# A change to a kernel

A Trainium2 kernel in raw Bass. Each change is traced through the code before it is run; then its result is given, and at the end why.

## The inputs

From the reference program:

~~~python
kernel_name = 'mk_xattn_ffn_d1_seqx_r8_b68cb5'
~~~

The reference program's inputs, by name, type and shape:

~~~text
x: float32 [8, 256, 128]
ctx_1024: float32 [8, 256, 128]
L0_xattn_W_Q: float32 [128, 128]
L0_xattn_W_K: float32 [128, 128]
L0_xattn_W_V: float32 [128, 128]
L0_xattn_W_O: float32 [128, 128]
L0_ffn_Wr: float32 [128, 8]
L0_ffn_br: float32 [8]
L0_ffn_W1: float32 [8, 128, 256]
L0_ffn_b1: float32 [8, 256]
L0_ffn_W2: float32 [8, 256, 128]
L0_ffn_b2: float32 [8, 128]
~~~

## The kernel

This version passes the check below. Parts that the changes do not touch are left out, as marked.

~~~python
from contextlib import ExitStack
import concourse.bass as bass
from concourse import mybir
F32 = mybir.dt.float32
F32R = mybir.dt.float32r
U32 = mybir.dt.uint32
ALU = mybir.AluOpType
ACT = mybir.ActivationFunctionType
AX = mybir.AxisListType
P = 128
EPS = 1e-5
def build(nc, x, ctx_t, w_attn, wr, br, w1, b1_t, w2, b2, out):
    B, S, D = x.shape
    H, DH = 8, D // 8
    E, HID = w1.shape[0], w1.shape[2]
    TT = S // P
    HC = HID // P
    PAIRS = H // 2
    UNITS = TT * TT
    HQ = H * P
    BANK = 512
    SCALE = float(DH) ** -0.5
    assert D == P and S == 256 and UNITS == 4
    with ExitStack() as stack:
        def sb(name, shape, dt=F32):
            return stack.enter_context(nc.sbuf_tensor(name, shape, dt))
        def ps(name, shape, dt=F32):
            return stack.enter_context(nc.psum_tensor(name, shape, dt))
        def sem(name):
            return stack.enter_context(nc.semaphore(name))
        ident = sb("ident", [P, P])
# ... lines 32 to 42 left out
        wr_parts = sb("wr_parts", [P, 2, E], F32R)
# ... lines 44 to 54 left out
        k_parts = sb("k_parts", [P, 2, S], F32R)
        k_stack = sb("k_stack", [P, PAIRS, S], F32R)
        q_stack = sb("q_stack", [P, PAIRS, 2, S], F32R)
        v_pad = sb("v_pad", [P, TT, H, 32])
        q_scratch = nc.dram_tensor("q_scratch", (P, 2, S), F32, kind="Internal").ap()
        k_scratch = nc.dram_tensor("k_scratch", (2, P, 2, S), F32, kind="Internal").ap()
        shift_m = sb("shift_m", [P, 2, P], F32R)
# ... lines 62 to 73 left out
        ln2_var = sb("ln2_var", [P, TT])
        ln2_rstd = sb("ln2_rstd", [P, TT])
        x1n = sb("x1n", [P, TT, D])
        x1T_hi = sb("x1T_hi", [P, S], F32R)
        x1T_lo = sb("x1T_lo", [P, S], F32R)
        logits_lo = sb("logits_lo", [P, TT, E])
        logits = sb("logits", [P, TT, E])
        top8 = sb("top8", [P, TT, 8])
# ... lines 82 to 88 left out
        chosen_exp = sb("chosen_exp", [P, TT, E])
        gate_sum = sb("gate_sum", [P, TT])
        gate_rcp = sb("gate_rcp", [P, TT])
        gates = sb("gates", [P, TT, E])
        gatesT = sb("gatesT", [E, S])
        hT = sb("hT", [P, 2, HC, S])
        acc = sb("acc", [P, TT, D])
# ... lines 96 to 99 left out
        misc_ps = ps("misc_ps", [P, BANK])
# ... lines 101 to 109 left out
        q_done, q_hi_made, q_lo_made, q_spilled = (
            sem("q_done"), sem("q_hi_made"), sem("q_lo_made"), sem("q_spilled"))
        k_done, k_hi_made, k_lo_made, k_spilled = (
            sem("k_done"), sem("k_hi_made"), sem("k_lo_made"), sem("k_spilled"))
        k_spilled2, k_stack_in, q_stack_in = sem("k_spilled2"), sem("k_stack_in"), sem("q_stack_in")
        v_done, v_taken = sem("v_done"), sem("v_taken")
# ... lines 116 to 120 left out
        av_done, heads_taken, wo_done, x1_made = (
            sem("av_done"), sem("heads_taken"), sem("wo_done"), sem("x1_made"))
        ln2_step, ln2_var_made, ln2_rstd_made, x1n_made = (
            sem("ln2_step"), sem("ln2_var_made"), sem("ln2_rstd_made"), sem("x1n_made"))
        x1T_done, x1T_hi_made, x1T_lo_made = sem("x1T_done"), sem("x1T_hi_made"), sem("x1T_lo_made")
        router_done, logits_made, router_step, rel_made, rel_exp_made, gates_made = (
            sem("router_done"), sem("logits_made"), sem("router_step"), sem("rel_made"),
            sem("rel_exp_made"), sem("gates_made"))
        gatesT_done, gatesT_taken, b2_done, b2_added = (
            sem("gatesT_done"), sem("gatesT_taken"), sem("b2_done"), sem("b2_added"))
        h_done, relu_made, y_done, gated, stored = (
            sem("h_done"), sem("relu_made"), sem("y_done"), sem("gated"), sem("stored"))
        ROUTER_STEPS = 9
        SUMS_BY_PE = UNITS - 1
        B2_AFTER = 1
        def wait(eng, semaphore, n):
            if not (isinstance(n, int) and n <= 0):
                eng.wait_ge(semaphore, n)
        def pipeline(eng, step):
            step(0, True, True, False, False)
            step(1, True, True, True, False)
            with eng.Fori(2, B - 1) as i:
                step(i, True, True, True, True)
            step(B - 1, True, False, True, True)
            step(B, False, False, True, True)
            step(B + 1, False, False, False, True)
        OLD = 3
        SLOTS = E
        def expert_up_at(slot, new, old):
            if slot < OLD:
                return (2, E - OLD + slot) if old else None
            return (1, slot - OLD) if new else None
# ... lines 153 to 156 left out
        def first_sum_ps(u):
            return (y_ps[:, 0, 0:P], y_ps[:, 1, 0:P], h_ps[:, 0:P])[u - 1]
        def two_banks(i):
            return isinstance(i, int) and i >= B
        def hidden(i, e):
            return score_ps[:, 0, 0:HC * S] if two_banks(i) and e % 2 else h_ps[:]
# ... lines 163 to 165 left out
            def load_tokens(b):
                wait(sp, xn_made, b)
                sp.dma_start(x_ln[:], x[b].rearrange("(t p) d -> p t d", p=P)).then_inc(x_ln_in, 16)
# ... lines 169 to 201 left out
            def step(i, attend, prepare, new, old):
                if prepare and new:
                    load_tokens(i + 1)
                    load_context(i + 1)
                if attend:
                    load_residual(i)
                if prepare and not new:
                    sp.dma_start(w1_sb[:], w1.rearrange("e d h -> d e h")).then_inc(w1_in, 16)
                if prepare:
                    spill_k(i + 1)
                    load_k_stack(i + 1)
                    spill_q(i + 1)
                    load_q_stack(i + 1)
                if prepare and not new:
                    sp.dma_start(w2_sb[:], w2.rearrange("e (c p) d -> p (e c) d", p=P)).then_inc(w2_in, 16)
                if old:
                    store(i - 2)
# ... lines 219 to 232 left out
            sp.wait_ge(stored, 16 * (B + 1))
        @block.tensor
        def _(pe):
            def transpose_tokens(b1, b2):
                if b1 is not None:
                    pe.wait_ge(xn_made, b1 + 1)
                    pe.wait_ge(k_hi_made, b1 + 1)
                    pe.wait_ge(k_lo_made, b1 + 1)
                if b2 is not None:
                    pe.wait_ge(x1n_made, b2 + 1)
                if b1 is not None:
                    for t in range(TT):
                        mm = nc.tensor.transpose(misc_ps[:, t * P:(t + 1) * P], xn[:, t, :], ident[:])
                    mm.then_inc(xnT_done, 1)
                if b2 is not None:
                    for t in range(TT):
                        mm = nc.tensor.transpose(misc_ps[:, S + t * P:S + (t + 1) * P], x1n[:, t, :], ident[:])
                    mm.then_inc(x1T_done, 1)
            def project_q(b):
                pe.wait_ge(xnT_taken, b + 1)
                nc.tensor.matmul(misc_ps[:, 0:S], w_qkvo[:, 0, :], xnT[:], start=True, stop=True).then_inc(q_done, 1)
            def project_k(b):
                pe.wait_ge(ctx_in, 16 * (b + 1))
                wait(pe, v_taken, b)
                wait(pe, heads_taken, b - 1)
                nc.tensor.matmul(misc_ps[:, S:2 * S], w_qkvo[:, 1, :], ctxT_in[:], start=True, stop=True).then_inc(k_done, 1)
            def project_v(b):
                for t in range(TT):
                    mm = nc.tensor.matmul(misc_ps[:, S + t * P:S + (t + 1) * P], ctxT_in[:, t * P:(t + 1) * P],
                                          w_qkvo[:, 2, :], start=True, stop=True)
                mm.then_inc(v_done, 1)
            def scores(b, u):
                n, kt, qt = UNITS * b + u, u // TT, u % TT
                if u == 0:
                    pe.wait_ge(k_stack_in, 32 * (b + 1))
                    pe.wait_ge(q_stack_in, 64 * (b + 1))
                wait(pe, exp_made, n - 1)
                for j in range(PAIRS):
                    mm = nc.tensor.matmul(
                        score_ps[:, u % 2, 2 * j * P:(2 * j + 2) * P], k_stack[:, j, kt * P:(kt + 1) * P],
                        q_stack[:, j, :, qt * P:(qt + 1) * P], start=(j % 2 == 0), stop=True,
                        skip_group_check=True)
                mm.then_inc(scores_done, 1)
            def subtract_max(b, u):
                pe.wait_ge(max_made, UNITS * b + u + 1)
                m4 = shift_m[:, u % 2, :].unsqueeze(1).to_broadcast([P, BANK // P, P])
                for half in range(2):
                    mm = nc.tensor.matmul(score_ps[:, u % 2, half * BANK:(half + 1) * BANK], neg_ident[:], m4,
                                          start=False, stop=True, skip_group_check=True)
                    if u == UNITS - 2 and half == 0:
                        mm.then_inc(stacks_free, 16)
                mm.then_inc(shifted, 1)
            def wait_for_b2_or_q(i, prepare, new):
                if new:
                    pe.wait_ge(b2_added, i)
                elif prepare:
                    pe.wait_ge(q_hi_made, i + 2)
                    pe.wait_ge(q_lo_made, i + 2)
            def attend_values(b):
                pe.wait_ge(attn0_made, b + 1)
                pe.wait_ge(attn_made, (UNITS - 1) * (b + 1))
                pe.wait_ge(v_taken, b + 1)
                for odd in range(2):
                    for kt in range(TT):
                        for g in range(PAIRS):
                            h = 2 * g + odd
                            mm = nc.tensor.matmul(misc_ps[32 * g:32 * g + 32, 0:S], v_pad[:, kt, h, :],
                                                  attn[:, kt, h, :], start=(odd == 0 and kt == 0),
                                                  stop=(odd == 1 and kt == TT - 1))
                mm.then_inc(av_done, 1)
            def project_out(b, attend):
                pe.wait_ge(heads_taken, b + 1)
                if attend:
                    pe.wait_ge(v_taken, b + 2)
                for t in range(TT):
                    mm = nc.tensor.matmul(misc_ps[:, t * P:(t + 1) * P], headsT[:, t * P:(t + 1) * P],
                                          w_qkvo[:, 3, :], start=True, stop=True)
                mm.then_inc(wo_done, 1)
            def route(b):
                if isinstance(b, int) and b == 0:
                    pe.wait_ge(wr_hi_made, 1)
                    pe.wait_ge(wr_lo_made, 1)
                for t in range(TT):
                    at = S + 2 * t * E
                    nc.tensor.matmul(misc_ps[:, at:at + 2 * E], x1T_hi[:, t * P:(t + 1) * P],
                                     wr_parts[:].rearrange("p k e -> p (k e)"), start=True, stop=True,
                                     skip_group_check=True)
                    mm = nc.tensor.matmul(misc_ps[:, at:at + E], x1T_lo[:, t * P:(t + 1) * P], wr_parts[:, 0, :],
                                          start=False, stop=True, skip_group_check=True)
                mm.then_inc(router_done, 1)
            def project_q_and_route(b1, b2):
                if b2 is not None:
                    pe.wait_ge(x1T_hi_made, b2 + 1)
                    pe.wait_ge(x1T_lo_made, b2 + 1)
                if b1 is not None:
                    project_q(b1)
                if b2 is not None:
                    route(b2)
            def transpose_gates(b, prepare):
                pe.wait_ge(gates_made, b + 1)
                if prepare:
                    pe.wait_ge(q_hi_made, b + 3)
                    pe.wait_ge(q_lo_made, b + 3)
                for t in range(TT):
                    mm = nc.tensor.transpose(misc_ps[0:E, t * P:(t + 1) * P], gates[:, t, :], ident[:])
                mm.then_inc(gatesT_done, 1)
            def gated_b2(b):
                pe.wait_ge(gatesT_taken, b + 1)
                for t in range(TT):
                    mm = nc.tensor.matmul(misc_ps[:, t * P:(t + 1) * P], gatesT[:, t * P:(t + 1) * P], b2_sb[:],
                                          start=True, stop=True)
                mm.then_inc(b2_done, 1)
            def expert_up(i, b, e):
                n = E * b + e
                if e == 0:
                    pe.wait_ge(x1T_hi_made, b + 1)
                    pe.wait_ge(x1T_lo_made, b + 1)
                if e == 0 and isinstance(b, int) and b == 0:
                    pe.wait_ge(w1_hi_made, 2)
# ... lines 352 to 355 left out
                else:
                    wait(pe, relu_made, n)
                for c in range(HC):
                    for k, (w, xt) in enumerate(((w1_lo, x1T_hi), (w1_hi, x1T_lo), (w1_hi, x1T_hi))):
                        mm = nc.tensor.matmul(hidden(i, e)[:, c * S:(c + 1) * S], w[:, e, c * P:(c + 1) * P], xt[:],
                                              start=(k == 0), stop=(k == 2))
                mm.then_inc(h_done, 1)
            def expert_down(b, e):
                n = E * b + e
                if e == 0 and isinstance(b, int) and b == 0:
                    pe.wait_ge(w2_in, 16)
                pe.wait_ge(relu_made, n + 1)
                wait(pe, gated, n - 1)
                for t in range(TT):
                    for c in range(HC):
                        mm = nc.tensor.matmul(y_ps[:, e % 2, t * D:(t + 1) * D], hT[:, e % 2, c, t * P:(t + 1) * P],
                                              w2_sb[:, e * HC + c, :], start=(c == 0), stop=(c == HC - 1))
                mm.then_inc(y_done, 1)
            def up(i, slot, new, old):
                if at := expert_up_at(slot, new, old):
                    expert_up(i, i - at[0], at[1])
            def down(i, slot, new, old):
                if at := expert_down_at(slot, new, old):
                    expert_down(i - at[0], at[1])
            def head_sum(b, u):
                n = UNITS * b + u
                pe.wait_ge(exp_made, n + 1)
                pe.wait_ge(sum_made, n)
                for h in range(H):
                    mm = nc.tensor.matmul(first_sum_ps(u), ident[:], e_sb[:, u, h * P:(h + 1) * P],
                                          start=(h == 0), stop=(h == H - 1))
                mm.then_inc(sum_made, 1)
            def first_step():
                project_k(1)
                subtract_max(0, 0)
                subtract_max(0, 1)
                transpose_tokens(1, None)
                scores(0, 2)
                project_q_and_route(1, None)
                scores(0, 3)
                subtract_max(0, 2)
                head_sum(0, 1)
                subtract_max(0, 3)
                head_sum(0, 2)
                wait_for_b2_or_q(0, True, False)
                project_v(1)
                head_sum(0, 3)
                attend_values(0)
                scores(1, 0)
                scores(1, 1)
            def step(i, attend, prepare, new, old):
                if prepare and not new:
                    first_step()
                    return
                f = i - 1 if new else None
                coming = i + 1 if prepare else None
                up(i, 0, new, old)
                if prepare:
                    project_k(i + 1)
                if new:
                    project_out(f, attend)
                if attend:
                    subtract_max(i, 0)
                down(i, 0, new, old)
                up(i, 1, new, old)
                if attend:
                    scores(i, 2)
                    subtract_max(i, 1)
                down(i, 1, new, old)
                up(i, 2, new, old)
                if attend:
                    scores(i, 3)
                transpose_tokens(coming, f)
                down(i, 2, new, old)
                if attend:
                    subtract_max(i, 2)
                project_q_and_route(coming, f)
                up(i, 3, new, old)
                if attend:
                    subtract_max(i, 3)
                down(i, 3, new, old)
                up(i, 4, new, old)
                down(i, 4, new, old)
                up(i, 5, new, old)
                if new:
                    transpose_gates(f, prepare)
                down(i, 5, new, old)
                up(i, 6, new, old)
                if new:
                    gated_b2(f)
                down(i, 6, new, old)
                up(i, 7, new, old)
                if prepare:
                    scores(i + 1, 0)
                wait_for_b2_or_q(i, prepare, new)
                if prepare:
                    project_v(i + 1)
                down(i, 7, new, old)
                if attend:
                    attend_values(i)
                if prepare:
                    scores(i + 1, 1)
            pe.wait_ge(ident_made, 1)
            pe.wait_ge(wq_in, 16)
            project_k(0)
            transpose_tokens(0, None)
            project_q(0)
            pe.wait_ge(q_hi_made, 1)
            pe.wait_ge(q_lo_made, 1)
            project_v(0)
            scores(0, 0)
            scores(0, 1)
            pe.wait_ge(neg_ident_made, 1)
# ... lines 469 to 471 left out
        def _(act):
            def take(dst, src, done, b, made):
                act.wait_ge(done, b + 1)
                nc.scalar.activation(dst, src, ACT.Copy).then_inc(made, 1)
# ... lines 476 to 480 left out
            def take_q_hi(b, new):
                if new:
                    act.wait_ge(router_done, b - 1)
                wait(act, q_spilled, 16 * b)
                take(q_parts[:, 0, :], misc_ps[:, 0:S], q_done, b, q_hi_made)
            def take_k_hi(b, new):
                if new:
                    act.wait_ge(x1_made, b - 1)
                wait(act, k_spilled, 16 * b)
                take(k_parts[:, 0, :], misc_ps[:, S:2 * S], k_done, b, k_hi_made)
            def take_v(b):
                wait(act, av_done, b)
                if isinstance(b, int) and b == 0:
                    act.wait_ge(v_zeroed, 1)
                dst = v_pad[:].rearrange("p k (j o) (a d) -> p (k j) (o a) d", o=2, d=DH)[:, :, 0:4:3, :]
                take(dst, misc_ps[:, S:2 * S].rearrange("p (n o d) -> p n o d", o=2, d=DH), v_done, b, v_taken)
            def exponentiate(b, u):
                n = UNITS * b + u
                act.wait_ge(shifted, n + 1)
                if u == 0:
                    wait(act, attn0_made, b)
                else:
                    wait(act, attn_made, (UNITS - 1) * (b - 1) + u)
                nc.scalar.activation(e_sb[:, u, :], score_ps[:, u % 2, :], ACT.Exp, scale=SCALE).then_inc(exp_made, 1)
            def invert_sum(b, u):
                n = UNITS * b + u
                act.wait_ge(sum_made, n + 1)
                src = first_sum_ps(u) if isinstance(b, int) and b == 0 and u > 0 else e_sum[:, u, :]
                nc.scalar.activation(log_sum[:, u, :], src, ACT.Ln).then_inc(log_made, 1)
                act.wait_ge(log_made, n + 1)
                nc.scalar.activation(e_rcp[:, u, :], log_sum[:, u, :], ACT.Exp, scale=-1.0).then_inc(rcp_made, 1)
            def take_heads(b):
                wait(act, wo_done, b)
                take(headsT[:], misc_ps[:, 0:S], av_done, b, heads_taken)
            def take_x1T_hi(b):
                wait(act, h_done, E * b)
                take(x1T_hi[:], misc_ps[:, S:2 * S], x1T_done, b, x1T_hi_made)
            def router_exp(b):
                act.wait_ge(rel_made, b + 1)
                nc.scalar.activation(rel_exp[:], rel[:], ACT.Exp).then_inc(rel_exp_made, 1)
            def take_gatesT(b):
                wait(act, b2_done, b)
                take(gatesT[:], misc_ps[0:E, 0:S], gatesT_done, b, gatesT_taken)
            def relu(i, b, e):
# ... lines 525 to 531 left out
            def relu_at(i, slot, new, old):
                if up := expert_up_at(slot, new, old):
                    relu(i, i - up[0], up[1])
            def first_step():
                take_k_hi(1, False)
                exponentiate(0, 0)
                exponentiate(0, 1)
                take_xnT(1, False)
                exponentiate(0, 2)
                take_q_hi(1, False)
                invert_sum(0, 0)
                exponentiate(0, 3)
                invert_sum(0, 1)
                invert_sum(0, 2)
                invert_sum(0, 3)
                split_w1()
                take_heads(0)
                take_v(1)
            def step(i, attend, prepare, new, old):
                if prepare and not new:
                    first_step()
                    return
                f = i - 1
                relu_at(i, 0, new, old)
                if attend:
                    exponentiate(i, 0)
                relu_at(i, 1, new, old)
                if prepare:
                    take_k_hi(i + 1, new)
                if attend:
                    exponentiate(i, 1)
                if prepare:
                    take_xnT(i + 1, new)
                if new:
                    take_x1T_hi(f)
                relu_at(i, 2, new, old)
                if attend:
                    exponentiate(i, 2)
                if prepare:
                    take_q_hi(i + 1, new)
                relu_at(i, 3, new, old)
                if attend:
                    exponentiate(i, 3)
                if new:
                    router_exp(f)
                relu_at(i, 4, new, old)
                if attend:
                    invert_sum(i, 0)
                    invert_sum(i, 1)
                relu_at(i, 5, new, old)
                if new:
                    take_gatesT(f)
                if attend:
                    invert_sum(i, 2)
                relu_at(i, 6, new, old)
                if attend:
                    invert_sum(i, 3)
                relu_at(i, 7, new, old)
                if prepare:
                    take_v(i + 1)
                if attend:
                    take_heads(i)
            def split_w1():
                act.wait_ge(w1_in, 16)
                for half in range(0, E, E // 2):
                    nc.scalar.activation(w1_hi[:, half:half + E // 2, :], w1_sb[:, half:half + E // 2, :],
                                         ACT.Copy).then_inc(w1_hi_made, 1)
# ... lines 599 to 606 left out
        def _(dve):
# ... lines 608 to 611 left out
            def norm_vars(b1, b2):
                if b1 is not None:
                    dve.wait_ge(ln1_step, 2 * b1 + 1)
                if b2 is not None:
                    dve.wait_ge(x1_made, b2 + 1)
                    norm_stats(x1, ln2_stats, ln2_step)
                if b1 is not None:
                    for t in range(TT):
                        op = nc.vector.bn_aggr(ln1_mv[:, t, :], ln1_stats[:, t, :])
                    op.then_inc(ln1_step, 1)
                    dve.wait_ge(ln1_step, 2 * b1 + 2)
                    if b2 is not None:
                        dve.wait_ge(ln2_step, 2 * b2 + 1)
                    nc.vector.tensor_scalar(ln1_var[:], ln1_mv[:, :, 1], EPS, None, ALU.add).then_inc(ln1_var_made, 1)
                if b2 is not None:
                    if b1 is None:
                        dve.wait_ge(ln2_step, 2 * b2 + 1)
                    for t in range(TT):
                        op = nc.vector.bn_aggr(ln2_mv[:, t, :], ln2_stats[:, t, :])
                    op.then_inc(ln2_step, 1)
                    dve.wait_ge(ln2_step, 2 * b2 + 2)
                    nc.vector.tensor_scalar(ln2_var[:], ln2_mv[:, :, 1], EPS, None, ALU.add).then_inc(ln2_var_made, 1)
# ... lines 634 to 636 left out
            def add_residual(b):
                dve.wait_ge(wo_done, b + 1)
                dve.wait_ge(x_res_in, 16 * (b + 1))
                wait(dve, gated, E * b - E + 1)
                nc.vector.tensor_tensor(x1[:].rearrange("p t d -> p (t d)"), misc_ps[:, 0:S],
                                        x_res[:].rearrange("p t d -> p (t d)"), ALU.add).then_inc(x1_made, 1)
            def ln2_end(b):
                dve.wait_ge(ln2_rstd_made, b + 1)
                wait(dve, x1T_done, b)
                for t in range(TT):
                    op = nc.vector.tensor_scalar(x1n[:, t, :], x1[:, t, :], ln2_mv[:, t, 0:1], ln2_rstd[:, t:t + 1],
                                                 ALU.subtract, ALU.mult)
                op.then_inc(x1n_made, 1)
            def low_part(dst, half, hi, hi_made, b, made):
                dve.wait_ge(hi_made, b + 1)
                nc.vector.tensor_tensor(dst, misc_ps[:, half * S:(half + 1) * S], hi.bitcast(F32), ALU.subtract).then_inc(made, 1)
            def q_lo(b):
                low_part(q_parts[:, 1, :], 0, q_parts[:, 0, :], q_hi_made, b, q_lo_made)
            def k_lo(b):
                low_part(k_parts[:, 1, :], 1, k_parts[:, 0, :], k_hi_made, b, k_lo_made)
            def x1T_low(b):
                wait(dve, h_done, E * b)
                low_part(x1T_lo[:], 1, x1T_hi[:], x1T_hi_made, b, x1T_lo_made)
            def head_max(b, u):
                dve.wait_ge(scores_done, UNITS * b + u + 1)
                nc.vector.tensor_reduce(shift_m[:, u % 2, :], score_ps[:, u % 2, :].rearrange("p (h q) -> p q h", h=H),
                                        AX.X, ALU.max).then_inc(max_made, 1)
            def normalize(b, u):
                kt, qt = u // TT, u % TT
                dve.wait_ge(rcp_made, UNITS * b + u + 1)
                if u == 1:
                    wait(dve, av_done, b)
                nc.vector.tensor_tensor(attn[:, kt, :, qt * P:(qt + 1) * P],
                                        e_sb[:, u, :].rearrange("p (h q) -> p h q", h=H),
                                        e_rcp[:, u, :].unsqueeze(1).to_broadcast([P, H, P]),
                                        ALU.mult).then_inc(attn_made, 1)
            def take_logits(b, prepare):
                dve.wait_ge(router_done, b + 1)
                if prepare:
                    dve.wait_ge(q_hi_made, b + 3)
                parts = misc_ps[:, S:S + 2 * TT * E].rearrange("p (t k e) -> p t k e", k=2, e=E)
                nc.vector.tensor_tensor(logits_lo[:], parts[:, :, 1, :], br_sb[:].unsqueeze(1).to_broadcast([P, TT, E]),
                                        ALU.add).then_inc(logits_lo_made, 1)
                dve.wait_ge(logits_lo_made, b + 1)
                nc.vector.tensor_tensor(logits[:], parts[:, :, 0, :], logits_lo[:], ALU.add).then_inc(logits_made, 1)
            def choose_experts(b):
                at = ROUTER_STEPS * b
                for t in range(TT):
                    op = nc.vector.max(top8[:, t, :], logits[:, t, :])
                op.then_inc(router_step, 1)
                dve.wait_ge(router_step, at + 1)
                nc.vector.tensor_tensor(rel[:], logits[:], top8[:, :, 0:1].to_broadcast([P, TT, E]),
                                        ALU.subtract).then_inc(rel_made, 1)
                for t in range(TT):
                    op = nc.vector.max_index(top8_at[:, t, :], top8[:, t, :], logits[:, t, :])
                op.then_inc(router_step, 1)
                dve.wait_ge(router_step, at + 2)
                nc.vector.tensor_copy(top8_at_f[:], top8_at[:]).then_inc(router_step, 1)
                dve.wait_ge(router_step, at + 3)
                for n, place in enumerate((first, second)):
                    nc.vector.tensor_tensor(place[:], iota8[:].unsqueeze(1).to_broadcast([P, TT, E]),
                                            top8_at_f[:, :, n:n + 1].to_broadcast([P, TT, E]),
                                            ALU.is_equal).then_inc(router_step, 1)
                dve.wait_ge(router_step, at + 5)
                nc.vector.tensor_tensor(chosen[:], first[:], second[:], ALU.add).then_inc(router_step, 1)
            def make_gates(b):
                at = ROUTER_STEPS * b
                dve.wait_ge(rel_exp_made, b + 1)
                dve.wait_ge(router_step, at + 6)
                nc.vector.tensor_tensor(chosen_exp[:], rel_exp[:], chosen[:], ALU.mult).then_inc(router_step, 1)
                dve.wait_ge(router_step, at + 7)
                nc.vector.tensor_reduce(gate_sum[:], chosen_exp[:], AX.X, ALU.add).then_inc(router_step, 1)
                dve.wait_ge(router_step, at + 8)
                nc.vector.reciprocal(gate_rcp[:], gate_sum[:]).then_inc(router_step, 1)
                dve.wait_ge(router_step, at + 9)
                nc.vector.tensor_tensor(gates[:], chosen_exp[:], gate_rcp[:].unsqueeze(2).to_broadcast([P, TT, E]),
                                        ALU.mult).then_inc(gates_made, 1)
            def add_expert(b, e):
                n = E * b + e
                dve.wait_ge(y_done, n + 1)
                wait(dve, gated, n)
                if e == 0:
                    dve.wait_ge(gates_made, b + 1)
                if e == B2_AFTER + 1:
                    dve.wait_ge(b2_added, b + 1)
                if e == E - 1:
                    dve.wait_ge(stored, 16 * (b + 1))
                src = x1 if e == 0 else acc
                dst = y_out if e == E - 1 else acc
                for t in range(TT):
                    op = nc.vector.scalar_tensor_tensor(out=dst[:, t, :], in0=y_ps[:, e % 2, t * D:(t + 1) * D],
                                                        scalar=gates[:, t, e:e + 1], in1=src[:, t, :],
                                                        op0=ALU.mult, op1=ALU.add)
                op.then_inc(gated, 1)
            def add_b2(b):
                dve.wait_ge(b2_done, b + 1)
                dve.wait_ge(gated, E * b + B2_AFTER + 1)
                nc.vector.tensor_tensor(acc[:].rearrange("p t d -> p (t d)"), misc_ps[:, 0:S],
                                        acc[:].rearrange("p t d -> p (t d)"), ALU.add).then_inc(b2_added, 1)
            def step(i, attend, prepare, new, old):
                if prepare and not new:
                    first_step()
                    return
                f, g = i - 1, i - 2
                if attend:
                    head_max(i, 1)
                if prepare:
                    ln1_begin(i + 1)
                if new:
                    add_residual(f)
                norm_vars(i + 1 if prepare else None, f if new else None)
                if old:
                    add_expert(g, 4)
                if prepare:
                    k_lo(i + 1)
                if new:
                    ln2_end(f)
                if attend:
                    head_max(i, 2)
                if old:
                    add_expert(g, 5)
                if new:
                    x1T_low(f)
                if attend:
                    head_max(i, 3)
                if old:
                    add_expert(g, 6)
                if new:
                    take_logits(f, prepare)
                    dve.wait_ge(logits_made, f + 1)
                if prepare:
                    q_lo(i + 1)
                if new:
                    choose_experts(f)
                if old:
                    add_expert(g, 7)
                if new:
                    make_gates(f)
                    add_expert(f, 0)
                if attend:
                    normalize(i, 1)
                if new:
                    add_expert(f, 1)
                if attend:
                    normalize(i, 2)
                if new:
                    add_b2(f)
                if attend:
                    normalize(i, 3)
                if new:
                    add_expert(f, 2)
                    add_expert(f, 3)
                if prepare:
                    head_max(i + 1, 0)
            def first_step():
                head_max(0, 1)
                k_lo(1)
                head_max(0, 2)
                head_max(0, 3)
                q_lo(1)
                normalize(0, 1)
                normalize(0, 2)
                normalize(0, 3)
                head_max(1, 0)
# ... lines 801 to 833 left out
            def ln1_rstd_of(b):
                rstd(b, ln1_var, ln1_var_made, ln1_rstd, ln1_rstd_made)
# ... lines 836 to 841 left out
            def head_sum(b, u):
                n = UNITS * b + u
                at = 0 if isinstance(n, int) and n == 0 else 2 * (n - SUMS_BY_PE)
                pool.wait_ge(exp_made, n + 1)
                e = e_sb[:, u, :]
                nc.gpsimd.tensor_tensor(half_sum[:], e[:, 0:HQ // 2], e[:, HQ // 2:HQ], ALU.add).then_inc(sum_step, 1)
                pool.wait_ge(sum_step, at + 1)
                nc.gpsimd.tensor_tensor(quarter_sum[:], half_sum[:, 0:HQ // 4], half_sum[:, HQ // 4:HQ // 2],
                                        ALU.add).then_inc(sum_step, 1)
                pool.wait_ge(sum_step, at + 2)
                if isinstance(n, int) and n == UNITS:
                    pool.wait_ge(sum_made, n)
                nc.gpsimd.tensor_tensor(e_sum[:, u, :], quarter_sum[:, 0:P], quarter_sum[:, P:2 * P],
                                        ALU.add).then_inc(sum_made, 1)
            def normalize(b, u, made):
                kt, qt = u // TT, u % TT
                pool.wait_ge(rcp_made, UNITS * b + u + 1)
                wait(pool, av_done, b)
                nc.gpsimd.tensor_tensor(attn[:, kt, :, qt * P:(qt + 1) * P],
                                        e_sb[:, u, :].rearrange("p (h q) -> p h q", h=H),
                                        e_rcp[:, u, :].unsqueeze(1).to_broadcast([P, H, P]),
                                        ALU.mult).then_inc(made, 1)
            def step(i, attend, prepare, new, old):
                if prepare and not new:
                    first_step()
                    return
                f = i - 1
                if prepare:
                    centre(i + 1)
                if new:
                    rstd(f, ln2_var, ln2_var_made, ln2_rstd, ln2_rstd_made)
                if prepare:
                    ln1_rstd_of(i + 1)
                    ln1_end(i + 1)
                if attend:
                    head_sum(i, 0)
                    head_sum(i, 1)
                    head_sum(i, 2)
                    head_sum(i, 3)
                    normalize(i, 0, attn0_made)
            def first_step():
                head_sum(0, 0)
                normalize(0, 0, attn0_made)
                for half in range(2):
                    pool.wait_ge(w1_hi_made, half + 1)
                    part = slice(half * E // 2, (half + 1) * E // 2)
                    nc.gpsimd.tensor_tensor(w1_lo[:, part, :], w1_sb[:, part, :], w1_hi[:, part, :].bitcast(F32),
                                            ALU.subtract).then_inc(w1_lo_made, 1)
# ... lines 890 to 902 left out
def kernel(x, ctx_1024, L0_xattn_W_Q, L0_xattn_W_K, L0_xattn_W_V, L0_xattn_W_O, L0_ffn_Wr, L0_ffn_br,
# ... lines 904 to 907 left out
    E, HID = L0_ffn_b1.shape
# ... lines 909 to 922 left out
    for name, a in given.items():
        a = np.ascontiguousarray(a)
        arrays[f"in_{name}"] = a
        args.append(nc.dram_tensor(f"in_{name}", a.shape, mybir.dt.from_np(a.dtype), kind="ExternalInput").ap())
    shape = tuple(np.asarray(x).shape)
    args.append(nc.dram_tensor("out_y", shape, F32, kind="ExternalOutput").ap())
# ... lines 929 to 932 left out
~~~

## The check

Each version is built for the chip and then run in the instruction-level simulator with its race detector on. The run must end, and the outputs must be finite and agree with the reference within bounds. A version can fail by a data race, a semaphore race, a deadlock, NaN or inf, wrong values, a read of memory that it has not written, or a refusal by the build. The simulator fills memory that was never written with NaN and refuses most reads of bytes that still belong to an earlier tile.

## Change 1, to the kernel above

~~~diff
--- before.py
+++ after.py
@@ -55,7 +55,7 @@
         k_parts = sb("k_parts", [P, 2, S], F32R)
         k_stack = sb("k_stack", [P, PAIRS, S], F32R)
         q_stack = sb("q_stack", [P, PAIRS, 2, S], F32R)
-        v_pad = sb("v_pad", [P, TT, H, 32])
+        v_pad = sb("v_pad", [P, 2, TT, H, 32])
         q_scratch = nc.dram_tensor("q_scratch", (P, 2, S), F32, kind="Internal").ap()
         k_scratch = nc.dram_tensor("k_scratch", (2, P, 2, S), F32, kind="Internal").ap()
         shift_m = sb("shift_m", [P, 2, P], F32R)
@@ -74,8 +74,8 @@
         ln2_var = sb("ln2_var", [P, TT])
         ln2_rstd = sb("ln2_rstd", [P, TT])
         x1n = sb("x1n", [P, TT, D])
-        x1T_hi = sb("x1T_hi", [P, S], F32R)
-        x1T_lo = sb("x1T_lo", [P, S], F32R)
+        x1T_hi = sb("x1T_hi", [P, 2, S], F32R)
+        x1T_lo = sb("x1T_lo", [P, 2, S], F32R)
         logits_lo = sb("logits_lo", [P, TT, E])
         logits = sb("logits", [P, TT, E])
         top8 = sb("top8", [P, TT, 8])
@@ -89,7 +89,7 @@
         chosen_exp = sb("chosen_exp", [P, TT, E])
         gate_sum = sb("gate_sum", [P, TT])
         gate_rcp = sb("gate_rcp", [P, TT])
-        gates = sb("gates", [P, TT, E])
+        gates = sb("gates", [P, 2, TT, E])
         gatesT = sb("gatesT", [E, S])
         hT = sb("hT", [P, 2, HC, S])
         acc = sb("acc", [P, TT, D])
@@ -132,19 +132,19 @@
             sem("h_done"), sem("relu_made"), sem("y_done"), sem("gated"), sem("stored"))
         ROUTER_STEPS = 9
         SUMS_BY_PE = UNITS - 1
-        B2_AFTER = 1
+        B2_AFTER = 2
         def wait(eng, semaphore, n):
             if not (isinstance(n, int) and n <= 0):
                 eng.wait_ge(semaphore, n)
         def pipeline(eng, step):
             step(0, True, True, False, False)
             step(1, True, True, True, False)
-            with eng.Fori(2, B - 1) as i:
+            for i in range(2, B - 1):
                 step(i, True, True, True, True)
             step(B - 1, True, False, True, True)
             step(B, False, False, True, True)
             step(B + 1, False, False, False, True)
-        OLD = 3
+        OLD = 5
         SLOTS = E
         def expert_up_at(slot, new, old):
             if slot < OLD:
@@ -233,7 +233,9 @@
             sp.wait_ge(stored, 16 * (B + 1))
         @block.tensor
         def _(pe):
-            def transpose_tokens(b1, b2):
+            def transpose_tokens(b1, b2, b3):
+                if b3 is not None:
+                    pe.wait_ge(b2_added, b3 + 1)
                 if b1 is not None:
                     pe.wait_ge(xn_made, b1 + 1)
                     pe.wait_ge(k_hi_made, b1 + 1)
@@ -256,7 +258,11 @@
                 wait(pe, v_taken, b)
                 wait(pe, heads_taken, b - 1)
                 nc.tensor.matmul(misc_ps[:, S:2 * S], w_qkvo[:, 1, :], ctxT_in[:], start=True, stop=True).then_inc(k_done, 1)
-            def project_v(b):
+            def project_v(b, routed):
+                pe.wait_ge(q_hi_made, b + 1)
+                pe.wait_ge(q_lo_made, b + 1)
+                if routed is not None:
+                    pe.wait_ge(logits_made, routed + 1)
                 for t in range(TT):
                     mm = nc.tensor.matmul(misc_ps[:, S + t * P:S + (t + 1) * P], ctxT_in[:, t * P:(t + 1) * P],
                                           w_qkvo[:, 2, :], start=True, stop=True)
@@ -282,13 +288,8 @@
                     if u == UNITS - 2 and half == 0:
                         mm.then_inc(stacks_free, 16)
                 mm.then_inc(shifted, 1)
-            def wait_for_b2_or_q(i, prepare, new):
-                if new:
-                    pe.wait_ge(b2_added, i)
-                elif prepare:
-                    pe.wait_ge(q_hi_made, i + 2)
-                    pe.wait_ge(q_lo_made, i + 2)
             def attend_values(b):
+                wait(pe, gatesT_taken, b)
                 pe.wait_ge(attn0_made, b + 1)
                 pe.wait_ge(attn_made, (UNITS - 1) * (b + 1))
                 pe.wait_ge(v_taken, b + 1)
@@ -296,7 +297,7 @@
                     for kt in range(TT):
                         for g in range(PAIRS):
                             h = 2 * g + odd
-                            mm = nc.tensor.matmul(misc_ps[32 * g:32 * g + 32, 0:S], v_pad[:, kt, h, :],
+                            mm = nc.tensor.matmul(misc_ps[32 * g:32 * g + 32, 0:S], v_pad[:, b % 2, kt, h, :],
                                                   attn[:, kt, h, :], start=(odd == 0 and kt == 0),
                                                   stop=(odd == 1 and kt == TT - 1))
                 mm.then_inc(av_done, 1)
@@ -314,10 +315,10 @@
                     pe.wait_ge(wr_lo_made, 1)
                 for t in range(TT):
                     at = S + 2 * t * E
-                    nc.tensor.matmul(misc_ps[:, at:at + 2 * E], x1T_hi[:, t * P:(t + 1) * P],
+                    nc.tensor.matmul(misc_ps[:, at:at + 2 * E], x1T_hi[:, b % 2, t * P:(t + 1) * P],
                                      wr_parts[:].rearrange("p k e -> p (k e)"), start=True, stop=True,
                                      skip_group_check=True)
-                    mm = nc.tensor.matmul(misc_ps[:, at:at + E], x1T_lo[:, t * P:(t + 1) * P], wr_parts[:, 0, :],
+                    mm = nc.tensor.matmul(misc_ps[:, at:at + E], x1T_lo[:, b % 2, t * P:(t + 1) * P], wr_parts[:, 0, :],
                                           start=False, stop=True, skip_group_check=True)
                 mm.then_inc(router_done, 1)
             def project_q_and_route(b1, b2):
@@ -331,13 +332,17 @@
             def transpose_gates(b, prepare):
                 pe.wait_ge(gates_made, b + 1)
                 if prepare:
-                    pe.wait_ge(q_hi_made, b + 3)
-                    pe.wait_ge(q_lo_made, b + 3)
-                for t in range(TT):
-                    mm = nc.tensor.transpose(misc_ps[0:E, t * P:(t + 1) * P], gates[:, t, :], ident[:])
+                    pe.wait_ge(v_taken, b + 3)
+                for t in range(TT):
+                    mm = nc.tensor.transpose(misc_ps[0:E, t * P:(t + 1) * P], gates[:, b % 2, t, :], ident[:])
                 mm.then_inc(gatesT_done, 1)
-            def gated_b2(b):
+            def gated_b2(b, prepare, new):
                 pe.wait_ge(gatesT_taken, b + 1)
+                if new:
+                    pe.wait_ge(x1_made, b + 2)
+                if prepare:
+                    pe.wait_ge(k_hi_made, b + 4)
+                    pe.wait_ge(k_lo_made, b + 4)
                 for t in range(TT):
                     mm = nc.tensor.matmul(misc_ps[:, t * P:(t + 1) * P], gatesT[:, t * P:(t + 1) * P], b2_sb[:],
                                           start=True, stop=True)
@@ -357,7 +362,7 @@
                     wait(pe, relu_made, n)
                 for c in range(HC):
                     for k, (w, xt) in enumerate(((w1_lo, x1T_hi), (w1_hi, x1T_lo), (w1_hi, x1T_hi))):
-                        mm = nc.tensor.matmul(hidden(i, e)[:, c * S:(c + 1) * S], w[:, e, c * P:(c + 1) * P], xt[:],
+                        mm = nc.tensor.matmul(hidden(i, e)[:, c * S:(c + 1) * S], w[:, e, c * P:(c + 1) * P], xt[:, b % 2, :],
                                               start=(k == 0), stop=(k == 2))
                 mm.then_inc(h_done, 1)
             def expert_down(b, e):
@@ -389,7 +394,7 @@
                 project_k(1)
                 subtract_max(0, 0)
                 subtract_max(0, 1)
-                transpose_tokens(1, None)
+                transpose_tokens(1, None, None)
                 scores(0, 2)
                 project_q_and_route(1, None)
                 scores(0, 3)
@@ -397,8 +402,7 @@
                 head_sum(0, 1)
                 subtract_max(0, 3)
                 head_sum(0, 2)
-                wait_for_b2_or_q(0, True, False)
-                project_v(1)
+                project_v(1, None)
                 head_sum(0, 3)
                 attend_values(0)
                 scores(1, 0)
@@ -408,6 +412,7 @@
                     first_step()
                     return
                 f = i - 1 if new else None
+                g = i - 2 if old else None
                 coming = i + 1 if prepare else None
                 up(i, 0, new, old)
                 if prepare:
@@ -421,11 +426,13 @@
                 if attend:
                     scores(i, 2)
                     subtract_max(i, 1)
+                if old:
+                    gated_b2(g, prepare, new)
                 down(i, 1, new, old)
                 up(i, 2, new, old)
                 if attend:
                     scores(i, 3)
-                transpose_tokens(coming, f)
+                transpose_tokens(coming, f, g)
                 down(i, 2, new, old)
                 if attend:
                     subtract_max(i, 2)
@@ -437,19 +444,16 @@
                 up(i, 4, new, old)
                 down(i, 4, new, old)
                 up(i, 5, new, old)
-                if new:
-                    transpose_gates(f, prepare)
+                if prepare:
+                    project_v(i + 1, f)
                 down(i, 5, new, old)
                 up(i, 6, new, old)
-                if new:
-                    gated_b2(f)
                 down(i, 6, new, old)
                 up(i, 7, new, old)
                 if prepare:
                     scores(i + 1, 0)
-                wait_for_b2_or_q(i, prepare, new)
-                if prepare:
-                    project_v(i + 1)
+                if new:
+                    transpose_gates(f, prepare)
                 down(i, 7, new, old)
                 if attend:
                     attend_values(i)
@@ -458,11 +462,9 @@
             pe.wait_ge(ident_made, 1)
             pe.wait_ge(wq_in, 16)
             project_k(0)
-            transpose_tokens(0, None)
+            transpose_tokens(0, None, None)
             project_q(0)
-            pe.wait_ge(q_hi_made, 1)
-            pe.wait_ge(q_lo_made, 1)
-            project_v(0)
+            project_v(0, None)
             scores(0, 0)
             scores(0, 1)
             pe.wait_ge(neg_ident_made, 1)
@@ -489,10 +491,10 @@
                 wait(act, k_spilled, 16 * b)
                 take(k_parts[:, 0, :], misc_ps[:, S:2 * S], k_done, b, k_hi_made)
             def take_v(b):
-                wait(act, av_done, b)
-                if isinstance(b, int) and b == 0:
+                wait(act, av_done, b - 1)
+                if b == 0:
                     act.wait_ge(v_zeroed, 1)
-                dst = v_pad[:].rearrange("p k (j o) (a d) -> p (k j) (o a) d", o=2, d=DH)[:, :, 0:4:3, :]
+                dst = v_pad[:, b % 2].rearrange("p k (j o) (a d) -> p (k j) (o a) d", o=2, d=DH)[:, :, 0:4:3, :]
                 take(dst, misc_ps[:, S:2 * S].rearrange("p (n o d) -> p n o d", o=2, d=DH), v_done, b, v_taken)
             def exponentiate(b, u):
                 n = UNITS * b + u
@@ -513,8 +515,8 @@
                 wait(act, wo_done, b)
                 take(headsT[:], misc_ps[:, 0:S], av_done, b, heads_taken)
             def take_x1T_hi(b):
-                wait(act, h_done, E * b)
-                take(x1T_hi[:], misc_ps[:, S:2 * S], x1T_done, b, x1T_hi_made)
+                wait(act, h_done, E * (b - 1))
+                take(x1T_hi[:, b % 2, :], misc_ps[:, S:2 * S], x1T_done, b, x1T_hi_made)
             def router_exp(b):
                 act.wait_ge(rel_made, b + 1)
                 nc.scalar.activation(rel_exp[:], rel[:], ACT.Exp).then_inc(rel_exp_made, 1)
@@ -545,8 +547,8 @@
                 invert_sum(0, 2)
                 invert_sum(0, 3)
                 split_w1()
+                take_v(1)
                 take_heads(0)
-                take_v(1)
             def step(i, attend, prepare, new, old):
                 if prepare and not new:
                     first_step()
@@ -579,16 +581,16 @@
                     invert_sum(i, 0)
                     invert_sum(i, 1)
                 relu_at(i, 5, new, old)
-                if new:
-                    take_gatesT(f)
+                if prepare:
+                    take_v(i + 1)
                 if attend:
                     invert_sum(i, 2)
                 relu_at(i, 6, new, old)
                 if attend:
                     invert_sum(i, 3)
                 relu_at(i, 7, new, old)
-                if prepare:
-                    take_v(i + 1)
+                if new:
+                    take_gatesT(f)
                 if attend:
                     take_heads(i)
             def split_w1():
@@ -655,8 +657,8 @@
             def k_lo(b):
                 low_part(k_parts[:, 1, :], 1, k_parts[:, 0, :], k_hi_made, b, k_lo_made)
             def x1T_low(b):
-                wait(dve, h_done, E * b)
-                low_part(x1T_lo[:], 1, x1T_hi[:], x1T_hi_made, b, x1T_lo_made)
+                wait(dve, h_done, E * (b - 1))
+                low_part(x1T_lo[:, b % 2, :], 1, x1T_hi[:, b % 2, :], x1T_hi_made, b, x1T_lo_made)
             def head_max(b, u):
                 dve.wait_ge(scores_done, UNITS * b + u + 1)
                 nc.vector.tensor_reduce(shift_m[:, u % 2, :], score_ps[:, u % 2, :].rearrange("p (h q) -> p q h", h=H),
@@ -709,7 +711,7 @@
                 dve.wait_ge(router_step, at + 8)
                 nc.vector.reciprocal(gate_rcp[:], gate_sum[:]).then_inc(router_step, 1)
                 dve.wait_ge(router_step, at + 9)
-                nc.vector.tensor_tensor(gates[:], chosen_exp[:], gate_rcp[:].unsqueeze(2).to_broadcast([P, TT, E]),
+                nc.vector.tensor_tensor(gates[:, b % 2], chosen_exp[:], gate_rcp[:].unsqueeze(2).to_broadcast([P, TT, E]),
                                         ALU.mult).then_inc(gates_made, 1)
             def add_expert(b, e):
                 n = E * b + e
@@ -725,7 +727,7 @@
                 dst = y_out if e == E - 1 else acc
                 for t in range(TT):
                     op = nc.vector.scalar_tensor_tensor(out=dst[:, t, :], in0=y_ps[:, e % 2, t * D:(t + 1) * D],
-                                                        scalar=gates[:, t, e:e + 1], in1=src[:, t, :],
+                                                        scalar=gates[:, b % 2, t, e:e + 1], in1=src[:, t, :],
                                                         op0=ALU.mult, op1=ALU.add)
                 op.then_inc(gated, 1)
             def add_b2(b):
@@ -746,48 +748,50 @@
                     add_residual(f)
                 norm_vars(i + 1 if prepare else None, f if new else None)
                 if old:
-                    add_expert(g, 4)
+                    add_expert(g, 2)
                 if prepare:
                     k_lo(i + 1)
+                if old:
+                    add_b2(g)
                 if new:
                     ln2_end(f)
                 if attend:
                     head_max(i, 2)
                 if old:
-                    add_expert(g, 5)
+                    add_expert(g, 3)
                 if new:
                     x1T_low(f)
                 if attend:
                     head_max(i, 3)
                 if old:
-                    add_expert(g, 6)
+                    add_expert(g, 4)
                 if new:
                     take_logits(f, prepare)
                     dve.wait_ge(logits_made, f + 1)
                 if prepare:
                     q_lo(i + 1)
+                if old:
+                    add_expert(g, 5)
                 if new:
                     choose_experts(f)
                 if old:
+                    add_expert(g, 6)
+                if new:
+                    make_gates(f)
+                if attend:
+                    normalize(i, 1)
+                if old:
                     add_expert(g, 7)
-                if new:
-                    make_gates(f)
+                if attend:
+                    normalize(i, 2)
+                if new:
                     add_expert(f, 0)
                 if attend:
-                    normalize(i, 1)
+                    normalize(i, 3)
+                if prepare:
+                    head_max(i + 1, 0)
                 if new:
                     add_expert(f, 1)
-                if attend:
-                    normalize(i, 2)
-                if new:
-                    add_b2(f)
-                if attend:
-                    normalize(i, 3)
-                if new:
-                    add_expert(f, 2)
-                    add_expert(f, 3)
-                if prepare:
-                    head_max(i + 1, 0)
             def first_step():
                 head_max(0, 1)
                 k_lo(1)
~~~

### Trace

1. The diff, hunk by hunk.
- `v_pad` gains a two-slot axis.
- `x1T_hi`, `x1T_lo` and `gates` gain one too, all indexed by `b % 2`.
- `B2_AFTER` goes 1 to 2, the `Fori` becomes a Python `range`, and `OLD` goes 3 to 5.
- `transpose_tokens` gains a `b2_added` wait for `b3`.
- `project_v` gains waits on `q_hi_made`, `q_lo_made` and optionally `logits_made`.
- `wait_for_b2_or_q` is removed; `attend_values` gains `gatesT_taken >= b`.
- `transpose_gates` swaps its q waits for `v_taken >= b + 3`.
- `gated_b2` moves one step later and gains `x1_made`, `k_hi_made` and `k_lo_made` waits.
- ACT: `take_v` waits `av_done >= b - 1`, moves ahead of `take_heads(0)` in `first_step`, and goes after `relu_at` 5 in `step`; `take_gatesT` moves after `relu_at` 7.
- DVE: the expert adds and `add_b2` are redistributed.

2. Partly left out: `expert_down_at`, part of `expert_up`, `relu`, `take_xnT`, `store` and the loaders. They are not guessed at. DVE's printed order (old experts 2 to 7, new 0 and 1) fits a down that trails the up by one slot.

3. Do the doubled buffers keep their old contents long enough? `take_x1T_hi(b)` waits `h_done >= E*(b-1)`, so every up of batch b-2, the slot's last user, has finished. `x1T_low` has the same wait. For b = 2 that is 8, batch 0 in full. `take_v(b)` waits `av_done >= b-1`, so batch b-2 has been consumed. For `gates`, the slot of f was last read by batch f-2: its adds are behind the `gated` count that `add_expert` of batch f-1 waited for on DVE, and its PE read is behind `b2_done`, which `add_b2` waited for. With the loop unrolled, `b % 2` is a plain integer. These close.

4. Expert slots: with `OLD = 5`, slots 0 to 4 run up of old experts 3 to 7, and slots 5 to 7 run new 0 to 2. The next step resumes at 3, so none is skipped. At i = B, slot 0 uses expert 3, odd, as expert 5 was, so `hidden` still selects `score_ps` first.

5. `misc_ps` is `[P, 512]` in fp32: 2048 bytes, one bank. The Trainium skill's PSUM page says that two engines may not touch one bank and quadrant at once, even at disjoint columns, so both halves must be ordered against each other. A middle step i = 2 (f = 1, g = 0):
- `project_k(3)` waits `v_taken >= 3` and `heads_taken >= 2`; `project_out(1)` follows. ACT's `take_k_hi(3)` waits `x1_made >= 2`, so both PE writes and DVE's residual read are over.
- `gated_b2(0)` waits `x1_made >= 2`, `k_hi_made >= 4` and `k_lo_made >= 4`. The bank is quiet.
- `transpose_tokens(3, 1, 0)` waits `b2_added >= 1`.
- `take_q_hi(3)` waits `router_done >= 2`; `take_logits(1)` waits `q_hi_made >= 4`; `project_v(3, 1)` waits q parts 4 and `logits_made >= 2`.
- `transpose_gates(1)` waits `v_taken >= 4`, so `take_v(3)` is over.
- `attend_values(2)` waits `gatesT_taken >= 2`. Through that chain it also follows `take_v(3)`.
The middle step is ordered.

6. Can the middle step deadlock? ACT's `take_v(3)` needs `project_v`, which needs `logits_made`. DVE reaches that after `add_expert(g, 4)`, whose down is in slot 2, already issued. `router_exp(f)` needs `rel_made`, after `add_expert(g, 5)`, down slot 3, before up 5. `add_expert(g, 7)` needs down slot 5, which asks only `gated` through expert 5. `head_max(i+1, 0)` needs scores issued before `transpose_gates`. No cycle in the printed order.

7. The tail. At i = B-1, `project_v` is absent, and `transpose_gates` is guarded by `gates_made`, which follows the logits reads. At i = B, `gated_b2(B-2, False, True)` waits `x1_made >= B`. At i = B+1, `gated_b2(B-1, False, False)` needs only `gatesT_taken`; nothing else uses the bank.

8. The first step has no gates, so the chain of step 5 does not exist there. PE issues `project_v(1, None)`, `head_sum(0, 3)`, `attend_values(0)`. ACT now issues `invert_sum(0, 3)`, `split_w1()`, `take_v(1)`, `take_heads(0)`. `take_v(1)` reads `misc_ps[:, S:2 * S]` once `v_done >= 2`; its other wait is `wait(act, av_done, 0)`, which emits nothing. `attend_values(0)` writes `misc_ps[32 * g:32 * g + 32, 0:S]` over all four quadrants. What holds it back from that read?

9. Its waits: `wait(pe, gatesT_taken, 0)` emits nothing; `attn0_made >= 1`; `attn_made >= 3`; `v_taken >= 1`, which `take_v(0)` already met. `attn_made` reaches 3 through `rcp_made >= 4`, set by `invert_sum(0, 3)`, which ACT issues before `take_v(1)`. So none of them implies `v_taken >= 2`, and ACT does not wait for `av_done >= 1`. PE's writes and ACT's read share a bank and quadrants with no order either way.

10. Was it ordered before? Yes: `take_heads(0)` came first on ACT and waited `av_done >= 1`, and `take_v(1)` itself waited `av_done >= 1`. Both guards are gone: the order was swapped and the count lowered. `project_out(0, True)` waiting `v_taken >= 2` comes too late to help. Could `split_w1` make the timing safe? It only delays ACT, after the point where PE may start, so it makes overlap possible rather than excluding it.

11. Values and space: the columns are disjoint, so bytes alone would not differ. The bank is the conflict. Growth is a few KiB per partition and the total cannot be formed from the printed lines.

12. Weighing: steady steps, tail and buffer slots close. The one fault is in `first_step`, where the bank of `misc_ps` is read by ACT for `take_v(1)` while PE may write it for `attend_values(0)`. The missing order holds on every schedule, though an actual overlap depends on timing. The forecast is a data race by bank conflict.

Verdict before the run: it fails with a data race (chance of passing: 17 in 100).

### Result

The version failed with a data race.

~~~text
PsumBankConflict: PSUM bank conflict (core 0): PE WRITE(misc_ps) and the earlier Activation READ(misc_ps) both use PSUM bank 7, partitions 0-31, and nothing orders them: the earlier instruction is Activation instruction #22 and engine PE is only synchronized with Activation instructions through #19.
Prior Instruction I-1940 : ACT Activation wait:S[v_done]>=2 out=[dt.float32@v_pad_set+512:[[1024, 128], [64, 8], [48, 2], [1, 16]]] in=[dt.float32@misc_ps_set+256:[[512, 128], [1, 256]], 0, 1, 0] func=ActivationFunctionType.Copy  update:S[v_taken]++1
Current Instruction I-355 :  PE Matmult wait:S[v_taken]>=1 out=[dt.float32@misc_ps_set:[[512, 32], [1, 256]]] in=[dt.float32@attn_set:[[4096, 128], [1, 256]], dt.float32@v_pad_set:[[1024, 128], [1, 32]]] start_tensor_calc=True stop_tensor_calc=False tile_size=(128, 32) tile_position=(0, 0) 
~~~

## Trying a fix

Steps 8 to 10 found it: ACT's `take_v(1)`, waiting `v_done` >= 2 and incrementing `v_taken`, reads bank 7 while the matmul of `attend_values(0)`, waiting only `v_taken` >= 1, writes it. PE's knowledge of ACT stops at #19, short of #22.

~~~diff
--- before.py
+++ after.py
@@ -405,4 +405,5 @@
                 project_v(1, None)
                 head_sum(0, 3)
+                pe.wait_ge(v_taken, 2)
                 attend_values(0)
                 scores(1, 0)
~~~

`v_taken` reaches 2 only when `take_v(1)` has completed, so PE then writes a quiet bank. No cycle appears: `project_v(1, None)` and `head_sum(0, 3)` are issued before the wait, and `take_v(1)` no longer needs `av_done`. Later steps get the order from `transpose_gates`, which waits `v_taken` >= b + 3. No space is added. The remaining risk is a second fault behind the first, likely in the moved expert slots or left-out waits; the printed order shows none. Chance of passing: 79 in 100.

The patched version passed the check.

The run confirms that waiting for `v_taken` at 2 before `attend_values(0)` removes the conflict and does not deadlock; the patched version was not run on a chip. The patch cures the fault and keeps the new ACT order. It gives up only starting those matmuls before `take_v(1)` ends, which also puts them behind `split_w1()`. By the printed code, a wait for `av_done` at 1 before `take_v(1)` would order the pair too, since `attend_values(0)` does not need that `take_v(1)`; it was not run.

## Why change 1 failed

The deciding rule, from the Trainium skill's PSUM page, is one bank and quadrant for one engine at a time, whatever the columns. Before the change, `take_v(1)` followed `take_heads(0)` on ACT, and both waited for `av_done` at 1, so the read came after the matmuls. The repair orders the pair the other way round.

On a chip an overlap would raise `PSUM_COLLISION` and corrupt the read, by that page; whether the timing overlaps is not run.

The trace in hindsight. Steps 8 to 10 decided it, and the message confirms the pair and the bank conflict that they forecast.

Step 6 says that down slot 5 "asks only `gated` through expert 5". `expert_down` also waits for `relu_made` at n + 1. ACT issues that relu at slot 4, before `take_v(3)`, so no cycle follows in the printed order; the body of `relu` is left out.

The patched version passed with the rest of the change in place, which agrees with what steps 5 to 7 conclude. Step 2 left `expert_down_at` open, and the expert order there rested on DVE's printed order.

To carry over. When a reorder lowers a wait or swaps two instructions on one engine, recheck the prologue for every pair sharing a PSUM bank: a steady-state chain through a later-stage semaphore can emit no wait for the first batch.
